# Four-layer cross-attention with narrow and wide heads over eight batches

A Trainium2 kernel in raw Bass, and a series of changes to it. Each change is traced through the code, then its result is given.

The kernel runs 32 jobs, one per layer and batch; layers 0 and 3 are narrow (RMS norm, sixteen heads of 8) and layers 1 and 2 are wide (sixteen heads of 64, with a column bias). Each job has two halves, numbered `o = 2 * n + h`, and every compute engine walks the same list of halves as a software pipeline. PE makes queries, scores, transposes, weighted values and output projections in eight PSUM banks. DVE, ACT and Pool form a softmax with its maximum subtracted and split fp32 operands into high and low parts, and DVE and ACT copy PSUM out. Rings such as `probs` and `probsT` hold three halves, and counting semaphores alone order the engines and the loads.

## The inputs

The reference program's inputs, by name, type and shape:

~~~text
x: float32 [8, 128, 128]
ctx_2048: float32 [8, 128, 256]
mask_S_fk1: float32 [128]
mask_S_fk0: float32 [128]
L0_xattn_wq: float32 [128, 128]
L0_xattn_wk: float32 [256, 32]
L0_xattn_wv: float32 [256, 32]
L0_xattn_wo: float32 [128, 128]
L0_xattn_norm_w: float32 [128]
L1_xattn_Wq: float32 [128, 1024]
L1_xattn_Wk: float32 [256, 1024]
L1_xattn_Wv: float32 [256, 1024]
L1_xattn_Wo: float32 [1024, 128]
L1_xattn_bo: float32 [128]
L1_xattn_token_indices_A: int32 [2]
L1_xattn_token_indices_B: int32 [2]
L2_xattn_Wq: float32 [128, 1024]
L2_xattn_Wk: float32 [256, 1024]
L2_xattn_Wv: float32 [256, 1024]
L2_xattn_Wo: float32 [1024, 128]
L2_xattn_bo: float32 [128]
L2_xattn_token_indices_A: int32 [2]
L2_xattn_token_indices_B: int32 [2]
L3_xattn_wq: float32 [128, 128]
L3_xattn_wk: float32 [256, 32]
L3_xattn_wv: float32 [256, 32]
L3_xattn_wo: float32 [128, 128]
L3_xattn_norm_w: float32 [128]
~~~

## The kernel

This version passes the check below.

~~~python
from contextlib import ExitStack
import numpy as np
import concourse.bass as bass
from concourse import mybir
ALU = mybir.AluOpType
ACT = mybir.ActivationFunctionType
F32 = mybir.dt.float32
F32R = mybir.dt.float32r
I32 = mybir.dt.int32
P = 128
B, T, C = 8, 128, 128
S, CT = 128, 256
HEADS = 16
WIDE_D, NARROW_D = 64, 8
KV_HEADS = 4
REP = HEADS // KV_HEADS
INNER = HEADS * WIDE_D
SUPPRESS = 20.0
NARROW_SCALE = float(1.0 / np.sqrt(np.float32(NARROW_D)))
EPS = 1e-5
CC = CT // P
IC = INNER // P
BANK = 512
PAIRS = B // 2
PAIR = 2 * S
NARROW = (0, 3)
LAYER_MASKS = 2 * 2
HUGE = 3.0e38
KV_C = KV_HEADS * NARROW_D
PART = KV_HEADS * NARROW_D
STACK = 3 * PART
NQ, NO = 0, 2 * REP * STACK
NARROW_COLS = NO + 2 * C
NK, NV = 0, 2 * CC * STACK
NARROW_KV = NV + 2 * CC * KV_C
PIECE = CC * BANK
WQ, WO = 0, INNER
QO_COLS = INNER + IC * C
ROWS = [(2 * turn + p, l) for turn in range(2) for l in range(4) for p in range(2)]
JOBS = [(l, 2 * p + b) for p, l in ROWS for b in range(2)]
NJOBS = len(JOBS)
NARROW_JOBS = [n for n, (l, b) in enumerate(JOBS) if l in NARROW]
WIDE_ROWS = [(p, l) for p, l in ROWS if l not in NARROW]
NARROW_ROWS = [(p, l) for p, l in ROWS if l in NARROW]
KV_RING = 3
KD_RING = 2
PROBS_RING = 3
PROBST_RING = 3
FILLS = {
    -1: ["kn0.0"],
    0: ["vn0"], 1: ["k0.0", "kn1.0"], 2: ["k0.1", "k0.2"], 3: ["k0.3", "v0.0"], 4: ["vn1", "v0.1"],
    5: ["v0.2", "bias"], 6: ["v0.3", "k1.0"], 7: ["k1.1", "k1.2"],
    8: ["k1.3"], 9: ["v1.0"], 10: ["v1.1", "kn0.3"], 11: ["v1.2", "vn2"], 12: ["v1.3", "k2.0"], 13: ["k2.1"],
    14: ["k2.2"], 15: ["k2.3", "v2.0"], 16: ["v2.1", "k3.0"], 17: ["k3.1"], 18: ["v2.2", "k3.2"], 19: ["v2.3"],
    20: ["k3.3"], 21: ["v3.0"], 22: ["v3.1"], 23: ["v3.2", "kn1.3"],
    24: ["v3.3"], 25: ["k4.0", "kn2.0"], 26: ["k4.1", "vn3"], 27: ["k4.2"], 28: ["k4.3"], 29: ["v4.0", "kn3.0"],
    30: ["v4.1", "v4.2"], 31: ["v4.3"], 32: ["k5.0", "k5.1"], 33: ["k5.2"], 34: ["k5.3", "v5.0"], 35: ["v5.1"],
    36: ["v5.2", "v5.3"], 37: ["k6.0"], 38: ["k6.1", "k6.2"], 39: ["k6.3", "v6.0"],
    41: ["v6.1"], 43: ["kn2.3", "v6.2"], 44: ["v6.3"], 45: ["k7.0"], 46: ["k7.1"], 47: ["k7.2"], 48: ["k7.3"],
    50: ["v7.0"], 52: ["v7.1"], 53: ["kn3.3"], 54: ["v7.2"], 55: ["v7.3"],
}
FILL_ORDER = [name for t in sorted(FILLS) for name in FILLS[t]]
LAST_FILL = max(FILLS)
KN_ORDER = [name for name in FILL_ORDER if name.startswith("kn")]
def fill_bank(name):
    return FILL_ORDER.index(name) % 2
def fill_count(name):
    return FILL_ORDER.index(name) // 2 + 1
def job(n):
    return JOBS[n] if 0 <= n < NJOBS else (None, None)
def is_narrow(n):
    return 0 <= n < NJOBS and JOBS[n][0] in NARROW
def is_wide(n):
    return 0 <= n < NJOBS and JOBS[n][0] not in NARROW
def uses(n, h):
    return sum(2 if is_wide(m) else 1 for m in range(n)) + (h + 1 if is_wide(n) else 1)
def scores_bank(o):
    return "fill" if o >= LAST_FILL + 2 and o % 2 == 1 else "scores"
def previous_scores(o):
    return next((m for m in range(o - 1, -1, -1) if scores_bank(m) == scores_bank(o)), None)
def query_half(n):
    return 2 * n - 3 if n >= 2 and is_narrow(n - 1) else 2 * n - 2
def narrow_index(n):
    return NARROW_JOBS.index(n)
def build(nc, xT, ctxT, narrow_w, narrow_kv, kv_w, qo_w, small, tokens, outT):
    with ExitStack() as ctx:
        def sb(name, shape, dt=F32):
            return ctx.enter_context(nc.sbuf_tensor(name, shape, dt))
        def sem(name):
            return ctx.enter_context(nc.semaphore(name))
        def pair(name):
            return [sem(f"{name}_{i}") for i in range(2)]
        def bank(name):
            return ctx.enter_context(nc.psum_tensor(name, [P, BANK], F32))
        scores_ps = [bank(f"scores_ps{i}") for i in range(2)]
        pt_ps = [bank(f"pt_ps{i}") for i in range(2)]
        fill_ps = [bank(f"fill_ps{i}") for i in range(2)]
        v_ps, q_ps = bank("v_ps"), bank("q_ps")
        banks = {"scores": scores_ps, "fill": fill_ps}
        y_ps, ms_ps = v_ps[:, 0:T], v_ps[:, T:T + 2]
        wn = sb("wn", [P, NARROW_COLS])
        wn_hi = sb("wn_hi", [P, NARROW_KV], F32R)
        wn_lo = sb("wn_lo", [P, NARROW_KV], F32R)
        w_qo = sb("w_qo", [P, 2, QO_COLS])
        w_hi = sb("w_hi", [P, 8, PIECE], F32R)
        w_lo = sb("w_lo", [P, 8, PIECE], F32R)
        smalls = sb("smalls", [P, P + REP + 4 + 2 + 1])
        identity = smalls[:, 0:P]
        rep_mask = smalls[:, P:P + REP]
        vec = smalls[:, P + REP:P + REP + 4]
        mask = smalls[:, P + REP + 4:P + REP + 6]
        key_index = smalls[:, P + REP + 6:]
        tok_i = sb("tok_i", [P, LAYER_MASKS, 2], I32)
        tok_f = sb("tok_f", [P, LAYER_MASKS, 4])
        suppress = sb("suppress", [P, 2])
        col_bias = sb("col_bias", [P, 2, S])
        no_bias = sb("no_bias", [P, 1])
        mean_w = sb("mean_w", [P, P])
        half_power = sb("half_power", [P, 1])
        x = sb("x", [P, B, T])
        x_sq = sb("x_sq", [P, 2, T])
        rms = sb("rms", [P, 2])
        inv_rms = sb("inv_rms", [P, 2])
        c_hi = sb("c_hi", [P, PAIRS, CC, PAIR], F32R)
        c_lo = sb("c_lo", [P, PAIRS, CC, PAIR], F32R)
        kT = sb("kT", [P, KV_RING, IC, PAIR])
        v = sb("v", [P, KV_RING, 2, INNER])
        kn_raw = sb("kn_raw", [P, 2, PAIR])
        kn = sb("kn", [P, 2, PAIR], F32R)
        kd = sb("kd", [P, KD_RING, KV_HEADS, S], F32R)
        vn = sb("vn", [P, B, 2, KV_C])
        v_narrow = sb("v_narrow", [P, 2, KV_HEADS * (PART + NARROW_D)])
        qT = sb("qT", [P, IC, T])
        qn = sb("qn", [P, 2, REP, T], F32R)
        oT = sb("oT", [P, IC, T])
        probs = sb("probs", [P, PROBS_RING, 2, BANK])
        probsT = sb("probsT", [P, PROBST_RING, 2, BANK])
        negmax = sb("negmax", [P, 2, 2, 4])
        rowsum = sb("rowsum", [P, 2, 2, 4])
        inv = sb("inv", [P, 2, 2, 4])
        keys_space = [kT[:, i].rearrange("p c t -> p (c t)") for i in range(KV_RING)]
        values_space = [v[:, i].rearrange("p b i -> p (b i)") for i in range(KV_RING)]
        PIECE_SPACE = [keys_space[1], keys_space[1], keys_space[2], keys_space[2],
                       values_space[1], values_space[1], keys_space[2], keys_space[2]]
        piece_in = [PIECE_SPACE[i][:, i % 2 * PIECE:(i % 2 + 1) * PIECE] for i in range(8)]
        CONTEXT_SPACE = [values_space[0], values_space[0], values_space[2], values_space[2]]
        c_in = [CONTEXT_SPACE[p][:, p % 2 * CC * PAIR:(p % 2 + 1) * CC * PAIR].rearrange("p (c t) -> p c t", c=CC)
                for p in range(PAIRS)]
        wn_in = oT[:].rearrange("p c t -> p (c t)")[:, 0:NARROW_KV]
        scratch = qT[:].rearrange("p c t -> p (c t)")
        diagonals = scratch[:, 0:2 * 2 * S].rearrange("p (j s) -> p j s", j=4)
        hits = sb("hits", [P, 2, 2])
        only_a = sb("only_a", [P, 2])
        tokens_loaded, smalls_loaded, qo_loaded = sem("tokens_loaded"), sem("smalls_loaded"), pair("qo_loaded")
        narrow_q_loaded, narrow_o_loaded, narrow_kv_loaded = (
            sem("narrow_q_loaded"), sem("narrow_o_loaded"), sem("narrow_kv_loaded"))
        x_loaded = [sem(f"x_loaded_{p}") for p in range(2)]
        c_loaded = [sem(f"c_loaded_{p}") for p in range(PAIRS)]
        piece_loaded = [sem(f"piece_loaded_{i}") for i in range(8)]
        narrow_hi, narrow_lo, norms_folded = sem("narrow_hi"), sem("narrow_lo"), sem("norms_folded")
        piece_hi = sem("piece_hi")
        piece_lo = [sem("piece_lo_0"), sem("piece_lo_1"), sem("piece_lo_2")]
        c_rounded, c_split = sem("c_rounded"), sem("c_split")
        rest_rounded, rest_split = sem("rest_rounded"), sem("rest_split")
        ones_made, zeros_made, setup_step, diagonals_made, bias_made = (
            sem("ones_made"), sem("zeros_made"), sem("setup_step"), sem("diagonals_made"), sem("bias_made"))
        sq_ready, rms_out, rms_made = sem("sq_ready"), sem("rms_out"), sem("rms_made")
        fill_full, fill_read = pair("fill_full"), pair("fill_read")
        kn_rounded, kn_split, kd_made, vn_made = sem("kn_rounded"), sem("kn_split"), sem("kd_made"), sem("vn_made")
        q_full, q_read, ms_full = sem("q_full"), sem("q_read"), sem("ms_full")
        qn_hi_made, qn_lo_made = sem("qn_hi_made"), sem("qn_lo_made")
        scores_full, scores_read = pair("scores_full"), pair("scores_read")
        exps_made, inv_made, probs_made = pair("exps_made"), pair("inv_made"), pair("probs_made")
        pt_full, pt_read = pair("pt_full"), pair("pt_read")
        v_full, v_read = sem("v_full"), sem("v_read")
        y_full, y_read = sem("y_full"), sem("y_read")
        out_stored = sem("out_stored")
        HALVES = [(n, h) for n in range(NJOBS + 2) for h in range(2)]
        def valid(o):
            return 0 <= o < 2 * NJOBS
        def scalar_copy(o):
            return valid(o) and is_narrow(o // 2)
        block = ctx.enter_context(nc.Block())
        @block.sync
        def _(sp):
            def piece(i):
                sp.dma_start(piece_in[i], kv_w[:, i]).then_inc(piece_loaded[i], 16)
            def context(p):
                sp.dma_start(c_in[p], ctxT[:, :, p * PAIR:(p + 1) * PAIR]).then_inc(c_loaded[p], 16)
            context(0)
            sp.dma_start(x[:, 0:2], xT[:, 0:2 * T].rearrange("c (b t) -> c b t", b=2)).then_inc(x_loaded[0], 16)
            sp.dma_start(wn[:, NQ:NO], narrow_w[:, NQ:NO]).then_inc(narrow_q_loaded, 16)
            sp.dma_start(smalls[:], small).then_inc(smalls_loaded, 16)
            piece(0)
            piece(1)
            context(1)
            sp.dma_start(wn[:, NO:], narrow_w[:, NO:]).then_inc(narrow_o_loaded, 16)
            piece(2)
            piece(3)
            sp.dma_start(x[:, 2:], xT[:, 2 * T:].rearrange("c (b t) -> c b t", b=B - 2)).then_inc(x_loaded[1], 16)
            sp.dma_start(w_qo[:, 0], qo_w[:, 0]).then_inc(qo_loaded[0], 16)
            piece(4)
            piece(5)
            context(2)
            context(3)
            for i in range(6, 8):
                sp.wait_ge(piece_lo[0], 4)
                piece(i)
            sp.dma_start(w_qo[:, 1], qo_w[:, 1]).then_inc(qo_loaded[1], 16)
            for n in range(NJOBS):
                l, b = job(n)
                if l == 3:
                    sp.wait_ge(y_read, n + 1)
                    sp.dma_start(outT[:, b * T:(b + 1) * T], x[:, b, :]).then_inc(out_stored, 16)
            sp.wait_ge(out_stored, 16 * B)
        @block.gpsimd
        def _(pool):
            def split_context(p):
                if p > 1:
                    pool.wait_ge(c_loaded[p], 16)
                    nc.gpsimd.tensor_copy(c_hi[:, p], c_in[p]).then_inc(rest_rounded, 1)
                pool.wait_ge(rest_rounded, p)
                nc.gpsimd.tensor_tensor(c_lo[:, p], c_in[p], c_hi[:, p].bitcast(F32),
                                        ALU.subtract).then_inc(rest_split, 1)
            def split_keys(name):
                i = KN_ORDER.index(name)
                pool.wait_ge(fill_read[fill_bank(name)], fill_count(name))
                nc.gpsimd.tensor_copy(kn[0:STACK, i % 2], kn_raw[0:STACK, i % 2]).then_inc(kn_rounded, 1)
                pool.wait_ge(kn_rounded, i + 1)
                low = slice(2 * PART, STACK)
                nc.gpsimd.tensor_tensor(kn[low, i % 2], kn_raw[low, i % 2], kn[low, i % 2].bitcast(F32), ALU.subtract
                                        ).then_inc(kn_split, 1)
            def diagonal_keys(n):
                l, b = job(n)
                i, order = narrow_index(n), KN_ORDER.index(f"kn{b // 2}.{l}")
                pool.wait_ge(kn_split, order + 1)
                if i >= KD_RING:
                    pool.wait_ge(scores_full[1], 2 * NARROW_JOBS[i - KD_RING] + 2)
                keys = kn[0:STACK, order % 2, b % 2 * S:(b % 2 + 1) * S].bitcast(F32)
                shape = [STACK, KV_HEADS, S]
                nc.gpsimd.tensor_tensor(kd[0:STACK, i % KD_RING], keys.unsqueeze(1).broadcast_to(shape),
                                        rep_mask[0:STACK].unsqueeze(2).broadcast_to(shape), ALU.mult).then_inc(kd_made, 1)
            def narrow_values(n):
                l, b = job(n)
                i, name = narrow_index(n), f"vn{b // 2}"
                pool.wait_ge(fill_read[fill_bank(name)], fill_count(name))
                if i >= 2:
                    m = NARROW_JOBS[i - 2]
                    pool.wait_ge(v_full, uses(m, 1))
                place = v_narrow[:, i % 2].rearrange("p (g s) -> p g s", g=KV_HEADS)[:, :, 0:NARROW_D]
                values = vn[:, b, NARROW.index(l)].rearrange("p (g d) -> p g d", g=KV_HEADS)
                nc.gpsimd.tensor_copy(place, values).then_inc(vn_made, 1)
            def inverse_root(n):
                pool.wait_ge(rms_out, narrow_index(n) + 1)
                nc.gpsimd.tensor_tensor(inv_rms[:, n % 2:n % 2 + 1], rms[:, n % 2:n % 2 + 1], half_power[:],
                                        ALU.pow).then_inc(rms_made, 1)
            def square(n):
                l, b = job(n)
                if l == 0:
                    pool.wait_ge(x_loaded[0 if b < 2 else 1], 16)
                else:
                    pool.wait_ge(y_read, JOBS.index((2, b)) + 1)
                if narrow_index(n) >= 2:
                    pool.wait_ge(ms_full, narrow_index(n) - 1)
                nc.gpsimd.tensor_tensor(x_sq[:, n % 2, :], x[:, b, :], x[:, b, :], ALU.mult).then_inc(sq_ready, 1)
            def normalise(o, side):
                pool.wait_ge(inv_made[side], o + 1)
                p4 = probs[:, o % PROBS_RING, side, :].rearrange("p (h k) -> p h k", h=4)
                nc.gpsimd.tensor_tensor(
                    p4, p4, inv[:, o % 2, side, :].unsqueeze(2).broadcast_to([P, 4, S]), ALU.mult,
                ).then_inc(probs_made[side], 1)
            def split_piece(i):
                pool.wait_ge(piece_hi, i + 1)
                nc.gpsimd.tensor_tensor(w_lo[:, i], piece_in[i], w_hi[:, i].bitcast(F32),
                                        ALU.subtract).then_inc(piece_lo[1], 1)
            def keys_half(n):
                return {0: None, 1: None, 2: 1}.get(n, 2 * n - 4)
            def half(o):
                if valid(o):
                    normalise(o, 0)
                    normalise(o, 1)
                for n in NARROW_JOBS:
                    if o == 2 * n - 2 and n > 0:
                        inverse_root(n)
                    if o == 2 * n - 4 and n >= 2:
                        square(n)
                    if o == keys_half(n):
                        if job(n)[1] % 2 == 0:
                            split_keys(f"kn{job(n)[1] // 2}.{job(n)[0]}")
                        diagonal_keys(n)
                    if o == 2 * n:
                        narrow_values(n)
                if o in (3, 4):
                    split_piece(o + 1)
                if o == 9:
                    split_context(2)
                if o == 10:
                    split_context(3)
            nc.gpsimd.memset(half_power[:], -0.5)
            nc.gpsimd.memset(mean_w[:], 1.0 / C).then_inc(ones_made, 1)
            nc.gpsimd.memset(v_narrow[:], 0.0).then_inc(zeros_made, 1)
            pool.wait_ge(zeros_made, 1)
            square(0)
            pool.wait_ge(smalls_loaded, 16)
            diagonal_keys(0)
            inverse_root(0)
            square(1)
            diagonal_keys(1)
            split_context(1)
            for n, h in HALVES:
                half(2 * n + h)
        @block.scalar
        def _(act):
            def round_piece(i):
                act.wait_ge(piece_loaded[i], 16)
                nc.scalar.activation(w_hi[:, i], piece_in[i], ACT.Copy).then_inc(piece_hi, 1)
            def fill_out(name):
                bank, count = fill_bank(name), fill_count(name)
                source = fill_ps[bank]
                act.wait_ge(fill_full[bank], count)
                if name.startswith("kn"):
                    i = KN_ORDER.index(name)
                    if i == 0:
                        nc.scalar.activation(kn[0:STACK, 0], source[0:STACK, 0:PAIR], ACT.Copy).then_inc(kn_rounded, 1)
                        return
                    if i >= 2:
                        before = KN_ORDER[i - 2]
                        last = max(n for n, (l, b) in enumerate(JOBS) if f"kn{b // 2}.{l}" == before)
                        act.wait_ge(kd_made, narrow_index(last) + 1)
                    nc.scalar.activation(kn_raw[0:STACK, i % 2], source[0:STACK, 0:PAIR], ACT.Copy).then_inc(fill_read[bank], 1)
                    return
                if name.startswith("vn"):
                    p = int(name[2])
                    nc.scalar.activation(vn[:, 2 * p:2 * p + 2].rearrange("p b l c -> p (b l c)"),
                                         source[:, 0:2 * 2 * KV_C], ACT.Copy).then_inc(fill_read[bank], 1)
                    return
                f, m = int(name[1]), int(name[3])
                if m == 0 and f == 0 and name[0] == "v":
                    act.wait_ge(rest_split, 1)
                if m == 0 and f == 1:
                    act.wait_ge(*((piece_lo[0], 2) if name[0] == "k" else (piece_lo[1], 2)))
                if m == 0 and f == 2:
                    act.wait_ge(*((piece_lo[2], 2) if name[0] == "k" else (rest_split, 3)))
                if name[0] == "k":
                    dst = kT[:, f % KV_RING, 2 * m:2 * m + 2, :].rearrange("p c t -> p (c t)")
                else:
                    dst = v[:, f % KV_RING, m // 2, m % 2 * BANK:(m % 2 + 1) * BANK]
                nc.scalar.activation(dst, source[:], ACT.Copy).then_inc(fill_read[bank], 1)
            def wide_queries(n, h):
                if n == 4:
                    act.wait_ge(bias_made, 1)
                act.wait_ge(q_full, uses(n, h))
                nc.scalar.activation(qT[:, 4 * h:4 * h + 4, :], q_ps[:].rearrange("p (c t) -> p c t", c=4),
                                     ACT.Copy, scale=-WIDE_D ** -0.5).then_inc(q_read, 1)
            def exponentials(o, side):
                act.wait_ge(scores_read[side], o + 1)
                for q in range(4):
                    e = probs[:, o % PROBS_RING, side, q * S:(q + 1) * S]
                    last = nc.scalar.activation(e, e, ACT.Exp, scale=-1.0, bias=negmax[:, o % 2, side, q:q + 1],
                                                accum_out=rowsum[:, o % 2, side, q:q + 1])
                last.then_inc(exps_made[side], 1)
            def half(n, h):
                o = 2 * n + h
                if h == 0 and is_wide(n):
                    wide_queries(n, 1)
                if h == 1 and is_wide(n + 1):
                    wide_queries(n + 1, 0)
                for name in FILLS.get(o - 1, [])[1:]:
                    if name != "bias":
                        fill_out(name)
                if valid(o):
                    exponentials(o, 0)
                if scalar_copy(o - 2):
                    act.wait_ge(pt_full[1], o - 1)
                    nc.scalar.activation(probsT[:, (o - 2) % PROBST_RING, 1, :], pt_ps[1][:], ACT.Copy).then_inc(pt_read[1], 1)
                if valid(o):
                    exponentials(o, 1)
                for name in FILLS.get(o, [])[:1]:
                    fill_out(name)
                if o in (0, 1):
                    round_piece(o + 2)
                if 3 <= o <= 6:
                    round_piece(o + 1)
            act.dma_start(wn_in, narrow_kv).then_inc(narrow_kv_loaded, 16)
            act.dma_start(tok_i[:].rearrange("p l t -> p (l t)"), tokens.broadcast_to([P, 2 * LAYER_MASKS])
                          ).then_inc(tokens_loaded, 16)
            act.wait_ge(c_loaded[0], 16)
            nc.scalar.activation(c_hi[:, 0], c_in[0], ACT.Copy).then_inc(c_rounded, 1)
            fill_out("kn0.0")
            act.wait_ge(narrow_kv_loaded, 16)
            nc.scalar.activation(wn_hi[:], wn_in, ACT.Copy).then_inc(narrow_hi, 1)
            round_piece(0)
            round_piece(1)
            act.wait_ge(c_loaded[1], 16)
            nc.scalar.activation(c_hi[:, 1], c_in[1], ACT.Copy).then_inc(rest_rounded, 1)
            for n, h in HALVES:
                half(n, h)
        @block.vector
        def _(dve):
            steps = [0]
            def setup(ins):
                steps[0] += 1
                ins.then_inc(setup_step, 1)
                dve.wait_ge(setup_step, steps[0])
            def norm_weights(n):
                wq = wn[:, NQ + n * REP * STACK:NQ + (n + 1) * REP * STACK]
                nc.vector.tensor_scalar(wq, wq, vec[:, n:n + 1], None, ALU.mult).then_inc(norms_folded, 1)
            def match_tokens():
                dve.wait_ge(tokens_loaded, 16)
                setup(nc.vector.tensor_copy(tok_f[:, :, 0:2], tok_i[:]))
                setup(nc.vector.tensor_scalar(tok_f[:, :, 2:4], tok_f[:, :, 0:2], float(S), None, ALU.add))
                setup(nc.vector.tensor_scalar(tok_f[:], tok_f[:], key_index, None, ALU.is_equal))
                setup(nc.vector.tensor_reduce(hits[:].rearrange("p l m -> p (l m)"), tok_f[:], mybir.AxisListType.X, ALU.max))
                setup(nc.vector.tensor_scalar(only_a[:], hits[:, :, 1], -1.0, 1.0, ALU.mult, ALU.add))
                setup(nc.vector.tensor_tensor(only_a[:], only_a[:], hits[:, :, 0], ALU.mult))
                for j in range(4):
                    on = hits[:, j, 1:2] if j < 2 else only_a[:, j - 2:j - 1]
                    nc.vector.tensor_scalar(diagonals[:, j, :], identity, on, None, ALU.mult).then_inc(diagonals_made, 1)
            def column_bias():
                bank = fill_bank("bias")
                setup(nc.vector.tensor_scalar(suppress[:], mask, -SUPPRESS * C, SUPPRESS * C, ALU.mult, ALU.add))
                dve.wait_ge(fill_full[bank], fill_count("bias"))
                columns = fill_ps[bank][:].rearrange("p (j s) -> p j s", j=4)
                setup(nc.vector.tensor_scalar(col_bias[:], columns[:, 0:2], suppress[:, 1:2], None, ALU.mult))
                setup(nc.vector.scalar_tensor_tensor(
                    out=col_bias[:], in0=columns[:, 2:4], scalar=suppress[:, 0:1], in1=col_bias[:],
                    op0=ALU.mult, op1=ALU.add))
                dve.sem_inc(fill_read[bank], 1)
                dve.sem_inc(bias_made, 1)
            def split_piece(i):
                dve.wait_ge(piece_hi, i + 1)
                nc.vector.tensor_tensor(w_lo[:, i], piece_in[i], w_hi[:, i].bitcast(F32),
                                        ALU.subtract).then_inc(piece_lo[0 if i < 4 else 2], 1)
            def first_keys_rest():
                dve.wait_ge(kn_rounded, 1)
                low = slice(2 * PART, STACK)
                nc.vector.tensor_tensor(kn[low, 0], fill_ps[fill_bank("kn0.0")][low, 0:PAIR], kn[low, 0].bitcast(F32),
                                        ALU.subtract).then_inc(kn_split, 1)
                dve.wait_ge(kn_split, 1)
                dve.sem_inc(fill_read[fill_bank("kn0.0")], 1)
            def mean_out(n):
                dve.wait_ge(ms_full, narrow_index(n) + 1)
                nc.vector.tensor_scalar(rms[:, n % 2:n % 2 + 1], ms_ps[:, 0:1], EPS, None, ALU.add
                                        ).then_inc(rms_out, 1)
            def narrow_queries(n):
                use = narrow_index(n) + 1
                dve.wait_ge(q_full, uses(n, 0))
                all_parts = qn[0:STACK, n % 2].rearrange("p r t -> p (r t)")
                nc.vector.tensor_scalar(all_parts, q_ps[0:STACK, :], -NARROW_SCALE, None, ALU.mult).then_inc(qn_hi_made, 1)
                dve.wait_ge(qn_hi_made, use)
                low = slice(PART, 2 * PART)
                rest = qn[low, n % 2].rearrange("p r t -> p (r t)")
                nc.vector.scalar_tensor_tensor(
                    out=rest, in0=q_ps[low, :], scalar=-NARROW_SCALE, in1=rest.bitcast(F32),
                    op0=ALU.mult, op1=ALU.subtract).then_inc(qn_lo_made, 1)
                dve.wait_ge(qn_lo_made, use)
                dve.sem_inc(q_read, 1)
            def scores_out(o, side):
                n, h = o // 2, o % 2
                l, b = job(n)
                bias = no_bias[:].broadcast_to([P, S]) if l in NARROW else col_bias[:, l - 1, :]
                scale = inv_rms[:, n % 2:n % 2 + 1] if l in NARROW else 1.0
                if l in NARROW and h == 0 and side == 0:
                    dve.wait_ge(rms_made, narrow_index(n) + 1)
                dve.wait_ge(scores_full[side], o + 1)
                for q in range(4):
                    cols = slice(q * S, (q + 1) * S)
                    last = nc.vector.tensor_tensor_reduce(
                        out=probs[:, o % PROBS_RING, side, cols], in0=banks[scores_bank(o)][side][:, cols], in1=bias, scale=scale,
                        scalar=HUGE, op0=ALU.add, op1=ALU.min, accum_out=negmax[:, o % 2, side, q:q + 1])
                last.then_inc(scores_read[side], 1)
            def inverse_sums(o, side):
                dve.wait_ge(exps_made[side], o + 1)
                nc.vector.reciprocal(inv[:, o % 2, side, :], rowsum[:, o % 2, side, :]).then_inc(inv_made[side], 1)
            def transposes_out(o, side):
                dve.wait_ge(pt_full[side], o + 1)
                nc.vector.tensor_copy(probsT[:, o % PROBST_RING, side, :], pt_ps[side][:]).then_inc(pt_read[side], 1)
            def outputs_out(n, h):
                dve.wait_ge(v_full, uses(n, h))
                if is_narrow(n):
                    nc.vector.tensor_copy(oT[:, 0, :], v_ps[:, 0:T]).then_inc(v_read, 1)
                else:
                    nc.vector.tensor_copy(oT[:, 4 * h:4 * h + 4, :], v_ps[:].rearrange("p (c q) -> p c q", c=4)
                                          ).then_inc(v_read, 1)
            def add_input(n):
                l, b = job(n)
                dve.wait_ge(y_full, n + 1)
                if l in NARROW:
                    ins = nc.vector.tensor_tensor(x[:, b, :], y_ps, x[:, b, :], ALU.add)
                else:
                    ins = nc.vector.scalar_tensor_tensor(out=x[:, b, :], in0=y_ps, scalar=vec[:, l + 1:l + 2],
                                                         in1=x[:, b, :], op0=ALU.add, op1=ALU.add)
                ins.then_inc(y_read, 1)
            def half(n, h):
                o = 2 * n + h
                if h == 1 and n >= 2:
                    add_input(n - 2)
                if h == 1 and is_narrow(n + 1):
                    mean_out(n + 1)
                if valid(o):
                    scores_out(o, 0)
                if valid(o - 1):
                    inverse_sums(o - 1, 1)
                if valid(o):
                    scores_out(o, 1)
                if valid(o - 3) and (h == 0 or is_wide(n - 1)):
                    outputs_out((o - 3) // 2, (o - 3) % 2)
                for m in NARROW_JOBS:
                    if m > 0 and query_half(m) == o - 1:
                        narrow_queries(m)
                if valid(o - 2):
                    transposes_out(o - 2, 0)
                    if not scalar_copy(o - 2):
                        transposes_out(o - 2, 1)
                if o == 0:
                    split_piece(0)
                if valid(o):
                    inverse_sums(o, 0)
                if o in (0, 1, 2):
                    split_piece(o + 1)
                if o == 3:
                    match_tokens()
                if o == 4:
                    norm_weights(1)
                if o == 5:
                    column_bias()
                if o in (6, 7):
                    split_piece(o)
            nc.vector.memset(no_bias[:], 0.0)
            dve.wait_ge(smalls_loaded, 16)
            dve.wait_ge(narrow_q_loaded, 16)
            norm_weights(0)
            first_keys_rest()
            mean_out(0)
            narrow_queries(0)
            dve.wait_ge(c_rounded, 1)
            nc.vector.tensor_tensor(c_lo[:, 0], c_in[0], c_hi[:, 0].bitcast(F32), ALU.subtract).then_inc(c_split, 1)
            dve.wait_ge(narrow_hi, 1)
            nc.vector.tensor_tensor(wn_lo[:], wn_in, wn_hi[:].bitcast(F32), ALU.subtract).then_inc(narrow_lo, 1)
            for n, h in HALVES:
                half(n, h)
        @block.tensor
        def _(pe):
            def three(out, stationary, moving):
                for n, ((a_hi, a_lo), (b_hi, b_lo)) in enumerate(zip(stationary, moving)):
                    nc.tensor.matmul(out, a_hi, b_hi, start=(n == 0), stop=False)
                    nc.tensor.matmul(out, a_lo, b_hi, start=False, stop=False)
                    last = nc.tensor.matmul(out, a_hi, b_lo, start=False, stop=(n == len(moving) - 1))
                return last
            def narrow_parts(first, cols):
                return wn_hi[:, first:first + cols], wn_lo[:, first:first + cols]
            def piece_parts(i, first, cols):
                return w_hi[:, i, first:first + cols], w_lo[:, i, first:first + cols]
            def context_split(p):
                if p == 0:
                    pe.wait_ge(c_split, 1)
                else:
                    pe.wait_ge(rest_split, p)
            def piece_split(i):
                if i < 4:
                    pe.wait_ge(piece_lo[0], i + 1)
                else:
                    pe.wait_ge(piece_lo[i // 2 - 1], i % 2 + 1)
            def project_context(name):
                bank, count = fill_bank(name), fill_count(name)
                out = fill_ps[bank]
                if count > 1:
                    pe.wait_ge(fill_read[bank], count - 1)
                if name == "kn0.0":
                    pe.wait_ge(narrow_kv_loaded, 16)
                    pe.wait_ge(c_loaded[0], 16)
                    for c in range(CC):
                        last = nc.tensor.matmul(out[0:STACK, 0:PAIR], wn_in[:, NK + c * STACK:NK + (c + 1) * STACK], c_in[0][:, c, :],
                                                start=(c == 0), stop=(c == CC - 1))
                elif name == "bias":
                    pe.wait_ge(diagonals_made, 4)
                    last = nc.tensor.matmul(out[:], mean_w[:], diagonals.rearrange("p j s -> p (j s)"), start=True, stop=True)
                elif name.startswith("kn"):
                    p, n = int(name[2]), NARROW.index(int(name[4]))
                    context_split(p)
                    pe.wait_ge(narrow_lo, 1)
                    last = three(out[0:STACK, 0:PAIR], [narrow_parts(NK + (n * CC + c) * STACK, STACK) for c in range(CC)],
                                 [(c_hi[:, p, c, :], c_lo[:, p, c, :]) for c in range(CC)])
                elif name.startswith("vn"):
                    p = int(name[2])
                    context_split(p)
                    pe.wait_ge(narrow_lo, 1)
                    for b in range(2):
                        keys = slice(b * S, (b + 1) * S)
                        last = three(out[:, b * 2 * KV_C:(b + 1) * 2 * KV_C],
                                     [(c_hi[:, p, c, keys], c_lo[:, p, c, keys]) for c in range(CC)],
                                     [narrow_parts(NV + c * 2 * KV_C, 2 * KV_C) for c in range(CC)])
                else:
                    f, m = int(name[1]), int(name[3])
                    p, l = WIDE_ROWS[f]
                    context_split(p)
                    first = 4 * (l - 1)
                    if name[0] == "k":
                        piece_split(first + m // 2)
                        for n in range(2):
                            chunk = 2 * m + n
                            last = three(out[:, n * PAIR:(n + 1) * PAIR],
                                         [piece_parts(first + chunk // 4, c * BANK + chunk % 4 * P, P)
                                          for c in range(CC)],
                                         [(c_hi[:, p, c, :], c_lo[:, p, c, :]) for c in range(CC)])
                    else:
                        b, n = m // 2, m % 2
                        piece_split(first + 2 + n)
                        keys = slice(b * S, (b + 1) * S)
                        last = three(out[:], [(c_hi[:, p, c, keys], c_lo[:, p, c, keys]) for c in range(CC)],
                                     [piece_parts(first + 2 + n, c * BANK, BANK) for c in range(CC)])
                last.then_inc(fill_full[bank], 1)
            def queries(n, h):
                l, b = job(n)
                if n > 0:
                    pe.wait_ge(q_read, uses(n, h) - 1)
                if l in NARROW:
                    if l == 0:
                        pe.wait_ge(x_loaded[0 if b < 2 else 1], 16)
                    else:
                        pe.wait_ge(y_read, JOBS.index((2, b)) + 1)
                        pe.wait_ge(norms_folded, 2)
                    for r in range(REP):
                        first = NQ + (NARROW.index(l) * REP + r) * STACK
                        last = nc.tensor.matmul(q_ps[0:STACK, r * T:(r + 1) * T], wn[:, first:first + STACK], x[:, b, :],
                                                start=True, stop=True)
                    last.then_inc(q_full, 1)
                    return
                pe.wait_ge(qo_loaded[l - 1], 16)
                pe.wait_ge(y_read, JOBS.index((l - 1, b)) + 1)
                for c in range(4):
                    first = WQ + (4 * h + c) * P
                    last = nc.tensor.matmul(q_ps[:, c * T:(c + 1) * T], w_qo[:, l - 1, first:first + P], x[:, b, :],
                                            start=True, stop=True)
                last.then_inc(q_full, 1)
            def mean_squares(n):
                pe.wait_ge(sq_ready, narrow_index(n) + 1)
                if n >= 3:
                    pe.wait_ge(v_read, uses(n - 3, 1))
                if n > 0 and is_narrow(n - 1):
                    pe.wait_ge(rms_out, narrow_index(n - 1) + 1)
                nc.tensor.matmul(ms_ps, x_sq[:, n % 2, :], mean_w[:, 0:2], start=True, stop=True).then_inc(ms_full, 1)
            def scores(n, h):
                o = 2 * n + h
                l, b = job(n)
                out, m = banks[scores_bank(o)], previous_scores(o)
                if m is None and o > 0:
                    for i in range(2):
                        pe.wait_ge(fill_read[i], len(FILL_ORDER[i::2]))
                if m is not None:
                    for side in range(2):
                        pe.wait_ge(scores_read[side], m + 1)
                if l in NARROW:
                    i = narrow_index(n)
                    pe.wait_ge(kd_made, i + 1)
                    pe.wait_ge(qn_lo_made, i + 1)
                    keys = kd[0:STACK, i % KD_RING].rearrange("p g k -> p (g k)")
                    for side in range(2):
                        nc.tensor.matmul(out[side][:], qn[0:STACK, n % 2, 2 * h + side, :], keys, start=True, stop=True
                                         ).then_inc(scores_full[side], 1)
                    return
                pe.wait_ge(q_read, uses(n, h))
                f = WIDE_ROWS.index((b // 2, l))
                for m in (2 * h, 2 * h + 1):
                    pe.wait_ge(fill_read[fill_bank(f"k{f}.{m}")], fill_count(f"k{f}.{m}"))
                for c in range(4):
                    for side in range(2):
                        rows = slice(side * WIDE_D, (side + 1) * WIDE_D)
                        last = nc.tensor.matmul(out[side][:, c * S:(c + 1) * S], qT[rows, 4 * h + c, :],
                                                kT[rows, f % KV_RING, 4 * h + c, b % 2 * S:(b % 2 + 1) * S],
                                                start=True, stop=True)
                        if c == 3:
                            last.then_inc(scores_full[side], 1)
            def transpose_probs(o):
                for side in range(2):
                    pe.wait_ge(probs_made[side], o + 1)
                    if o > 0:
                        pe.wait_ge(pt_read[side], o)
                    for q in range(4):
                        cols = slice(q * S, (q + 1) * S)
                        last = nc.tensor.transpose(pt_ps[side][:, cols], probs[:, o % PROBS_RING, side, cols], identity)
                    last.then_inc(pt_full[side], 1)
            def weighted_values(n, h):
                o = 2 * n + h
                l, b = job(n)
                if l in NARROW and h == 0:
                    return
                if n > 0:
                    pe.wait_ge(v_read, uses(n, h) - 1)
                if n > 0 and (h == 0 or l in NARROW):
                    pe.wait_ge(y_read, n)
                if is_narrow((o + 4) // 2):
                    pe.wait_ge(rms_out, narrow_index((o + 4) // 2) + 1)
                for side in range(2):
                    pe.wait_ge(pt_read[side], o + 1)
                if l in NARROW:
                    i = narrow_index(n)
                    pe.wait_ge(vn_made, i + 1)
                    for g in range(KV_HEADS):
                        for r in range(REP):
                            last = nc.tensor.matmul(v_ps[PART * r:PART * (r + 1), 0:T],
                                                    v_narrow[:, i % 2, PART * g:PART * (g + 1)],
                                                    probsT[:, (o - 1 + r // 2) % PROBST_RING, r % 2, g * T:(g + 1) * T], start=(g == 0),
                                                    stop=(g == KV_HEADS - 1))
                    last.then_inc(v_full, 1)
                    return
                f = WIDE_ROWS.index((b // 2, l))
                name = f"v{f}.{2 * (b % 2) + h}"
                pe.wait_ge(fill_read[fill_bank(name)], fill_count(name))
                for c in range(4):
                    for side in range(2):
                        head = 8 * h + 2 * c + side
                        last = nc.tensor.matmul(
                            v_ps[side * WIDE_D:(side + 1) * WIDE_D, c * T:(c + 1) * T],
                            v[:, f % KV_RING, b % 2, head * WIDE_D:(head + 1) * WIDE_D],
                            probsT[:, o % PROBST_RING, side, c * T:(c + 1) * T], start=True, stop=True)
                last.then_inc(v_full, 1)
            def output_projection(n):
                l, b = job(n)
                pe.wait_ge(v_read, uses(n, 1))
                if n == 0:
                    pe.wait_ge(narrow_o_loaded, 16)
                for c in range(1 if l in NARROW else IC):
                    if l in NARROW:
                        first = NO + NARROW.index(l) * C
                        w = wn[:, first:first + C]
                    else:
                        first = WO + c * C
                        w = w_qo[:, l - 1, first:first + C]
                    last = nc.tensor.matmul(y_ps, w, oT[:, c, :], start=(c == 0),
                                            stop=(c == (1 if l in NARROW else IC) - 1))
                last.then_inc(y_full, 1)
            def half(n, h):
                o = 2 * n + h
                if valid(o):
                    scores(n, h)
                if valid(o - 3) and is_wide((o - 3) // 2):
                    weighted_values((o - 3) // 2, (o - 3) % 2)
                if valid(o - 2):
                    transpose_probs(o - 2)
                if valid(o - 3) and is_narrow((o - 3) // 2):
                    weighted_values((o - 3) // 2, (o - 3) % 2)
                for name in FILLS.get(o, []):
                    project_context(name)
                for m in NARROW_JOBS:
                    if m > 0 and query_half(m) == o:
                        queries(m, 0)
                if is_wide(n + 1):
                    queries(n + 1, h)
                if h == 0 and is_narrow(n + 1):
                    mean_squares(n + 1)
                if h == 0 and n >= 2:
                    output_projection(n - 2)
            def warm_up(count):
                for _ in range(count):
                    nc.tensor.matmul(pt_ps[0][:, 0:T], mean_w[:], mean_w[:], start=True, stop=True)
            pe.wait_ge(ones_made, 1)
            warm_up(9)
            project_context("kn0.0")
            warm_up(2)
            pe.wait_ge(norms_folded, 1)
            queries(0, 0)
            mean_squares(0)
            warm_up(6)
            for n, h in HALVES:
                half(n, h)
def kernel(**inputs):
    from concourse import bacc
    from concourse.bass_utils import run_bass_kernel_spmd
    a = {k: np.ascontiguousarray(x) for k, x in inputs.items()}
    def chunks(w):
        return w.reshape(-1, P, w.shape[1]).transpose(1, 0, 2).reshape(P, -1)
    def narrow_keys(w):
        return chunks(np.tile(w, (1, 3)))
    def narrow_queries(w):
        w = w.reshape(C, KV_HEADS, REP, NARROW_D).transpose(0, 2, 1, 3).reshape(C, REP, PART)
        return np.tile(w, (1, 1, 3)).reshape(C, REP * STACK)
    def narrow_outputs(w):
        return w.reshape(KV_HEADS, REP, NARROW_D, C).transpose(1, 0, 2, 3).reshape(C, C)
    def pieces(w):
        return w.reshape(CC, P, 2, BANK).transpose(1, 2, 0, 3).reshape(P, 2, PIECE)
    narrow_w = np.concatenate([narrow_queries(a[f"L{l}_xattn_wq"]) for l in NARROW]
                              + [narrow_outputs(a[f"L{l}_xattn_wo"]) for l in NARROW], axis=1)
    narrow_kv = np.concatenate(
        [narrow_keys(a[f"L{l}_xattn_wk"]) for l in NARROW]
        + [chunks(np.concatenate([a[f"L{l}_xattn_wv"] for l in NARROW], axis=1))], axis=1)
    kv_w = np.concatenate([pieces(a[f"L{l}_xattn_{w}"]) for l in (1, 2) for w in ("Wk", "Wv")], axis=1)
    qo_w = np.stack([np.concatenate([chunks(a[f"L{l}_xattn_{w}"]) for w in ("Wq", "Wo")], axis=1) for l in (1, 2)],
                    axis=1)
    vectors = [a[name] for name in ("L0_xattn_norm_w", "L3_xattn_norm_w", "L1_xattn_bo", "L2_xattn_bo",
                                    "mask_S_fk1", "mask_S_fk0")]
    tokens = np.concatenate([a[f"L{l}_xattn_token_indices_{m}"] for l in (1, 2) for m in "AB"])[None, :]
    if tokens.dtype.itemsize == 8:
        tokens = tokens.view(np.int32)[:, ::2]
    row = np.arange(P)
    constants = np.concatenate([np.eye(P), row[:, None] // NARROW_D % REP == np.arange(REP)], axis=1)
    arrays = {
        "xT": a["x"].reshape(B * T, C).T,
        "ctxT": a["ctx_2048"].reshape(B * S, CC, P).transpose(2, 1, 0),
        "narrow_w": narrow_w, "narrow_kv": narrow_kv, "kv_w": kv_w, "qo_w": qo_w,
        "small": np.concatenate([constants.astype(np.float32), np.stack(vectors, axis=1),
                                 row[:, None].astype(np.float32)], axis=1),
        "tokens": tokens,
    }
    nc = bacc.Bacc("TRN2", target_bir_lowering=False, num_devices=1)
    arrays = {f"in_{k}": np.ascontiguousarray(x) for k, x in arrays.items()}
    args = [nc.dram_tensor(k, x.shape, mybir.dt.from_np(x.dtype), kind="ExternalInput").ap()
            for k, x in arrays.items()]
    args.append(nc.dram_tensor("outT", (C, B * T), F32, kind="ExternalOutput").ap())
    build(nc, *args)
    r = run_bass_kernel_spmd(nc, [arrays], core_ids=[0])
    return np.ascontiguousarray(r.results[0]["outT"].T).reshape(B, T, C)
~~~

## The check

Each version is built for the chip and then run in the instruction-level simulator with its race detector on. The run must end, and the outputs must be finite and agree with the reference within bounds. A version can fail by a data race (a PSUM bank conflict among them), a semaphore race, a deadlock, NaN or inf, wrong values, a read of memory that it has not written, or a refusal by the build. The simulator fills memory that was never written with NaN and refuses most reads of bytes that still belong to an earlier tile.

## Change 1, to the kernel above

~~~diff
--- before.py
+++ after.py
@@ -153,7 +153,7 @@
         only_a = sb("only_a", [P, 2])
         tokens_loaded, smalls_loaded, qo_loaded = sem("tokens_loaded"), sem("smalls_loaded"), pair("qo_loaded")
         narrow_q_loaded, narrow_o_loaded, narrow_kv_loaded = (
-            sem("narrow_q_loaded"), sem("narrow_o_loaded"), sem("narrow_kv_loaded"))
+            pair("narrow_q_loaded"), sem("narrow_o_loaded"), sem("narrow_kv_loaded"))
         x_loaded = [sem(f"x_loaded_{p}") for p in range(2)]
         c_loaded = [sem(f"c_loaded_{p}") for p in range(PAIRS)]
         piece_loaded = [sem(f"piece_loaded_{i}") for i in range(8)]
@@ -187,14 +187,17 @@
                 sp.dma_start(piece_in[i], kv_w[:, i]).then_inc(piece_loaded[i], 16)
             def context(p):
                 sp.dma_start(c_in[p], ctxT[:, :, p * PAIR:(p + 1) * PAIR]).then_inc(c_loaded[p], 16)
+            def narrow_q(n):
+                cols = slice(NQ + n * REP * STACK, NQ + (n + 1) * REP * STACK)
+                sp.dma_start(wn[:, cols], narrow_w[:, cols]).then_inc(narrow_q_loaded[n], 16)
             context(0)
+            narrow_q(0)
             sp.dma_start(x[:, 0:2], xT[:, 0:2 * T].rearrange("c (b t) -> c b t", b=2)).then_inc(x_loaded[0], 16)
-            sp.dma_start(wn[:, NQ:NO], narrow_w[:, NQ:NO]).then_inc(narrow_q_loaded, 16)
-            sp.dma_start(smalls[:], small).then_inc(smalls_loaded, 16)
             piece(0)
             piece(1)
             context(1)
             sp.dma_start(wn[:, NO:], narrow_w[:, NO:]).then_inc(narrow_o_loaded, 16)
+            narrow_q(1)
             piece(2)
             piece(3)
             sp.dma_start(x[:, 2:], xT[:, 2 * T:].rearrange("c (b t) -> c b t", b=B - 2)).then_inc(x_loaded[1], 16)
@@ -381,14 +384,15 @@
                     round_piece(o + 2)
                 if 3 <= o <= 6:
                     round_piece(o + 1)
+            act.dma_start(smalls[:], small).then_inc(smalls_loaded, 16)
             act.dma_start(wn_in, narrow_kv).then_inc(narrow_kv_loaded, 16)
             act.dma_start(tok_i[:].rearrange("p l t -> p (l t)"), tokens.broadcast_to([P, 2 * LAYER_MASKS])
                           ).then_inc(tokens_loaded, 16)
+            act.wait_ge(narrow_kv_loaded, 16)
+            nc.scalar.activation(wn_hi[:], wn_in, ACT.Copy).then_inc(narrow_hi, 1)
             act.wait_ge(c_loaded[0], 16)
             nc.scalar.activation(c_hi[:, 0], c_in[0], ACT.Copy).then_inc(c_rounded, 1)
             fill_out("kn0.0")
-            act.wait_ge(narrow_kv_loaded, 16)
-            nc.scalar.activation(wn_hi[:], wn_in, ACT.Copy).then_inc(narrow_hi, 1)
             round_piece(0)
             round_piece(1)
             act.wait_ge(c_loaded[1], 16)
@@ -403,6 +407,7 @@
                 ins.then_inc(setup_step, 1)
                 dve.wait_ge(setup_step, steps[0])
             def norm_weights(n):
+                dve.wait_ge(narrow_q_loaded[n], 16)
                 wq = wn[:, NQ + n * REP * STACK:NQ + (n + 1) * REP * STACK]
                 nc.vector.tensor_scalar(wq, wq, vec[:, n:n + 1], None, ALU.mult).then_inc(norms_folded, 1)
             def match_tokens():
@@ -528,15 +533,14 @@
                     split_piece(o)
             nc.vector.memset(no_bias[:], 0.0)
             dve.wait_ge(smalls_loaded, 16)
-            dve.wait_ge(narrow_q_loaded, 16)
             norm_weights(0)
+            dve.wait_ge(narrow_hi, 1)
+            nc.vector.tensor_tensor(wn_lo[:], wn_in, wn_hi[:].bitcast(F32), ALU.subtract).then_inc(narrow_lo, 1)
             first_keys_rest()
             mean_out(0)
             narrow_queries(0)
             dve.wait_ge(c_rounded, 1)
             nc.vector.tensor_tensor(c_lo[:, 0], c_in[0], c_hi[:, 0].bitcast(F32), ALU.subtract).then_inc(c_split, 1)
-            dve.wait_ge(narrow_hi, 1)
-            nc.vector.tensor_tensor(wn_lo[:], wn_in, wn_hi[:].bitcast(F32), ALU.subtract).then_inc(narrow_lo, 1)
             for n, h in HALVES:
                 half(n, h)
         @block.tensor
@@ -700,7 +704,7 @@
                         for r in range(REP):
                             last = nc.tensor.matmul(v_ps[PART * r:PART * (r + 1), 0:T],
                                                     v_narrow[:, i % 2, PART * g:PART * (g + 1)],
-                                                    probsT[:, (o - 1 + r // 2) % PROBST_RING, r % 2, g * T:(g + 1) * T], start=(g == 0),
+                                                    probsT[:, r // 2, r % 2, g * T:(g + 1) * T], start=(g == 0),
                                                     stop=(g == KV_HEADS - 1))
                     last.then_inc(v_full, 1)
                     return
@@ -713,7 +717,7 @@
                         last = nc.tensor.matmul(
                             v_ps[side * WIDE_D:(side + 1) * WIDE_D, c * T:(c + 1) * T],
                             v[:, f % KV_RING, b % 2, head * WIDE_D:(head + 1) * WIDE_D],
-                            probsT[:, o % PROBST_RING, side, c * T:(c + 1) * T], start=True, stop=True)
+                            probsT[:, h, side, c * T:(c + 1) * T], start=True, stop=True)
                 last.then_inc(v_full, 1)
             def output_projection(n):
                 l, b = job(n)
@@ -734,7 +738,7 @@
                 o = 2 * n + h
                 if valid(o):
                     scores(n, h)
-                if valid(o - 3) and is_wide((o - 3) // 2):
+                if valid(o - 3):
                     weighted_values((o - 3) // 2, (o - 3) % 2)
                 if valid(o - 2):
                     transpose_probs(o - 2)
~~~

The change splits the narrow query load by layer, moves the `smalls` load and the `wn_hi`/`wn_lo` split, indexes `probsT` by half in `weighted_values`, and calls it before `transpose_probs`. Two things are to be checked: whether `weighted_values` reads the `probsT` slots that `transposes_out` and the scalar copy wrote for its halves, and whether every reader of `smalls` and `wn` follows the load it needs.

`transposes_out` and the scalar copy store half `o` in slot `o % PROBST_RING`, one of three. The narrow branch now reads slots 0 and 1. Job 0's halves 0 and 1 lie there, but job 1's halves 2 and 3 lie in slots 2 and 0, so job 1 reads wrong slots in PE half 6. DVE and Pool wait for `smalls_loaded`, PE's transposes follow Pool's `probs_made`, and `norm_weights` waits on `narrow_q_loaded[n]`, so the loads hold.

PE half 4 comes before half 6. There `if valid(o - 3):` calls `weighted_values(0, 1)`, and the call under `is_narrow((o - 3) // 2)` still stands after `transpose_probs`, so job 0 is computed twice. The first call raises `v_full` to 1. `outputs_out(0, 1)` waits for `uses(0, 1)`, which is 1, and reads `v_ps[:, 0:T]`.

The second call skips its `v_read` wait because `n > 0` is false, and the first call already met its other waits. Its sixteen matmuls rewrite `v_ps` with nothing ordering them against DVE's read: a bank collision under the Trainium skill's page "PSUM — Partial Sum Buffer".

Verdict: it fails with a data race.

Result: the version failed with a data race.

~~~text
PsumBankConflict: PSUM bank conflict (core 0): DVE READ(v_ps) and the earlier PE WRITE(v_ps) both use PSUM bank 6, partitions 0-31, and nothing orders them: the earlier instruction is PE instruction #165 and engine DVE is only synchronized with PE instructions through #152. Two engines may not access one 2048-byte PSUM bank within the same 32-partition quadrant at the same time, reads included and whether or not their bytes overlap (here partitions 0-31 on PE and 0-127 on DVE): the bank is one single-ported RAM per partition and the hardware does not arbitrate. On trn2 the NEFF runs to completion and NRT reports TRAINIUM_NC_ERROR_TYPE_PSUM_COLLISION (NRT_EXEC_COMPLETED_WITH_ERR, code 1004), a colliding read can return corrupted data and a colliding Activation or DVE write is mostly dropped; measured for every pairing of a PE write, an Activation read or write and a DVE read or write in one block, clean across quadrants and across banks. Order the two with a semaphore wait, or put them on different banks. (neuron-cc's scheduler fences such pairs, in a pass concourse does not run; Tile serializes the accesses to each PSUM bank.)
[cut]
~~~

## Change 2, to the kernel above

~~~diff
--- before.py
+++ after.py
@@ -153,7 +153,7 @@
         only_a = sb("only_a", [P, 2])
         tokens_loaded, smalls_loaded, qo_loaded = sem("tokens_loaded"), sem("smalls_loaded"), pair("qo_loaded")
         narrow_q_loaded, narrow_o_loaded, narrow_kv_loaded = (
-            sem("narrow_q_loaded"), sem("narrow_o_loaded"), sem("narrow_kv_loaded"))
+            pair("narrow_q_loaded"), sem("narrow_o_loaded"), sem("narrow_kv_loaded"))
         x_loaded = [sem(f"x_loaded_{p}") for p in range(2)]
         c_loaded = [sem(f"c_loaded_{p}") for p in range(PAIRS)]
         piece_loaded = [sem(f"piece_loaded_{i}") for i in range(8)]
@@ -187,14 +187,17 @@
                 sp.dma_start(piece_in[i], kv_w[:, i]).then_inc(piece_loaded[i], 16)
             def context(p):
                 sp.dma_start(c_in[p], ctxT[:, :, p * PAIR:(p + 1) * PAIR]).then_inc(c_loaded[p], 16)
+            def narrow_q(n):
+                cols = slice(NQ + n * REP * STACK, NQ + (n + 1) * REP * STACK)
+                sp.dma_start(wn[:, cols], narrow_w[:, cols]).then_inc(narrow_q_loaded[n], 16)
             context(0)
+            narrow_q(0)
             sp.dma_start(x[:, 0:2], xT[:, 0:2 * T].rearrange("c (b t) -> c b t", b=2)).then_inc(x_loaded[0], 16)
-            sp.dma_start(wn[:, NQ:NO], narrow_w[:, NQ:NO]).then_inc(narrow_q_loaded, 16)
-            sp.dma_start(smalls[:], small).then_inc(smalls_loaded, 16)
             piece(0)
             piece(1)
             context(1)
             sp.dma_start(wn[:, NO:], narrow_w[:, NO:]).then_inc(narrow_o_loaded, 16)
+            narrow_q(1)
             piece(2)
             piece(3)
             sp.dma_start(x[:, 2:], xT[:, 2 * T:].rearrange("c (b t) -> c b t", b=B - 2)).then_inc(x_loaded[1], 16)
@@ -381,14 +384,15 @@
                     round_piece(o + 2)
                 if 3 <= o <= 6:
                     round_piece(o + 1)
+            act.dma_start(smalls[:], small).then_inc(smalls_loaded, 16)
             act.dma_start(wn_in, narrow_kv).then_inc(narrow_kv_loaded, 16)
             act.dma_start(tok_i[:].rearrange("p l t -> p (l t)"), tokens.broadcast_to([P, 2 * LAYER_MASKS])
                           ).then_inc(tokens_loaded, 16)
+            act.wait_ge(narrow_kv_loaded, 16)
+            nc.scalar.activation(wn_hi[:], wn_in, ACT.Copy).then_inc(narrow_hi, 1)
             act.wait_ge(c_loaded[0], 16)
             nc.scalar.activation(c_hi[:, 0], c_in[0], ACT.Copy).then_inc(c_rounded, 1)
             fill_out("kn0.0")
-            act.wait_ge(narrow_kv_loaded, 16)
-            nc.scalar.activation(wn_hi[:], wn_in, ACT.Copy).then_inc(narrow_hi, 1)
             round_piece(0)
             round_piece(1)
             act.wait_ge(c_loaded[1], 16)
@@ -403,6 +407,7 @@
                 ins.then_inc(setup_step, 1)
                 dve.wait_ge(setup_step, steps[0])
             def norm_weights(n):
+                dve.wait_ge(narrow_q_loaded[n], 16)
                 wq = wn[:, NQ + n * REP * STACK:NQ + (n + 1) * REP * STACK]
                 nc.vector.tensor_scalar(wq, wq, vec[:, n:n + 1], None, ALU.mult).then_inc(norms_folded, 1)
             def match_tokens():
@@ -528,15 +533,14 @@
                     split_piece(o)
             nc.vector.memset(no_bias[:], 0.0)
             dve.wait_ge(smalls_loaded, 16)
-            dve.wait_ge(narrow_q_loaded, 16)
             norm_weights(0)
+            dve.wait_ge(narrow_hi, 1)
+            nc.vector.tensor_tensor(wn_lo[:], wn_in, wn_hi[:].bitcast(F32), ALU.subtract).then_inc(narrow_lo, 1)
             first_keys_rest()
             mean_out(0)
             narrow_queries(0)
             dve.wait_ge(c_rounded, 1)
             nc.vector.tensor_tensor(c_lo[:, 0], c_in[0], c_hi[:, 0].bitcast(F32), ALU.subtract).then_inc(c_split, 1)
-            dve.wait_ge(narrow_hi, 1)
-            nc.vector.tensor_tensor(wn_lo[:], wn_in, wn_hi[:].bitcast(F32), ALU.subtract).then_inc(narrow_lo, 1)
             for n, h in HALVES:
                 half(n, h)
         @block.tensor
~~~

The change splits the narrow query load into one transfer and semaphore per layer, issues the `smalls` load from the scalar queue, and makes `wn_hi` and `wn_lo` earlier. Two things are to be checked: whether each `norm_weights` call follows the loads of `smalls` and its own columns of `wn`, and whether the new order around `narrow_hi`, `c_rounded` and `first_keys_rest` leaves no cycle of waits.

`REP * STACK` is 384, so `narrow_q(0)` fills columns 0 to 383 of `wn` and `narrow_q(1)` columns 384 to 767, each on its own semaphore. `norm_weights(n)` waits for `narrow_q_loaded[n]` before scaling those 384 columns, and `dve.wait_ge(smalls_loaded, 16)` precedes the first call. PE reads layer 0's weights after `norms_folded` reaches 1 and layer 3's after 2. DVE passes `q_full` for job 0 before the second increment, so the first wait is met by the right one. Pool's own `smalls_loaded` wait covers `rep_mask` and, through `probs_made`, PE's `identity`. Every reader follows its load.

ACT waits for `narrow_kv_loaded` and `c_loaded[0]`, loads with no wait ahead of them, then for `fill_full[0]`. PE's `kn0.0` needs those loads and `ones_made` only. So `narrow_hi`, `c_rounded` and `kn_rounded` rise without DVE. DVE then needs `ms_full` and `q_full`; PE supplies both from `x_loaded[0]`, `norms_folded`, raised before these DVE waits, and `sq_ready`, raised by Pool before it waits on `kn_split`. No circle forms.

Verdict: it passes the check.

Result: the version passed the check.

## Change 3, to the kernel above

~~~diff
--- before.py
+++ after.py
@@ -474,7 +474,7 @@
                 nc.vector.reciprocal(inv[:, o % 2, side, :], rowsum[:, o % 2, side, :]).then_inc(inv_made[side], 1)
             def transposes_out(o, side):
                 dve.wait_ge(pt_full[side], o + 1)
-                nc.vector.tensor_copy(probsT[:, o % PROBST_RING, side, :], pt_ps[side][:]).then_inc(pt_read[side], 1)
+                nc.vector.tensor_copy(probsT[:, o % 2, side, :], pt_ps[side][:]).then_inc(pt_read[side], 1)
             def outputs_out(n, h):
                 dve.wait_ge(v_full, uses(n, h))
                 if is_narrow(n):
@@ -700,7 +700,7 @@
                         for r in range(REP):
                             last = nc.tensor.matmul(v_ps[PART * r:PART * (r + 1), 0:T],
                                                     v_narrow[:, i % 2, PART * g:PART * (g + 1)],
-                                                    probsT[:, (o - 1 + r // 2) % PROBST_RING, r % 2, g * T:(g + 1) * T], start=(g == 0),
+                                                    probsT[:, r // 2, r % 2, g * T:(g + 1) * T], start=(g == 0),
                                                     stop=(g == KV_HEADS - 1))
                     last.then_inc(v_full, 1)
                     return
~~~

The change makes `transposes_out` write `probsT` at `o % 2` and makes the narrow branch of `weighted_values` read it at `r // 2`. Two things are to be checked: whether every `probsT` read, narrow or wide and on either side, names the slot that `transposes_out` or the scalar copy filled for that half, and whether no slot is rewritten before `weighted_values` has read it.

`scalar_copy` is true for narrow halves, so their side 0 goes through `transposes_out` to slot `o % 2`, while side 1 goes through ACT's `probsT[:, (o - 2) % PROBST_RING, 1, :]`, still modulo 3. For job 1, halves 2 and 3, side 0 lies in slots 0 and 1, where `r // 2` looks, but side 1 lies in slots 2 and 0. Wide halves are stored at `o % 2` and read at `o % PROBST_RING`. The narrow mismatch would give wrong values.

In PE half 6, `transpose_probs(4)` precedes `weighted_values(1, 1)`. The transposes raise `pt_full[1]` to 5, and ACT waits for exactly that before writing half 4's side 1 into slot 4 % 3 = 1. Job 1's matmuls with `r = 3` read slot 1, side 1, later in PE's program order, and no ACT wait before the copy counts them. DVE's side 0 is covered, since `outputs_out(1, 1)` waits for `v_full` at 2 before `transposes_out(4, 0)`.

ACT can therefore overwrite the slot under job 1's read. This arises before any wide job, the first being job 4, and before outputs are compared.

Verdict: it fails with a data race.

Result: the version failed with a data race.

~~~text
RaceCondition: Single-core race (core 0)
WRITE(probsT) without proper synchronization with prior op READ(probsT) which is PE instruction #211, but this WRITE is only synchronized with PE instructions through #207.
Prior Instruction I-3287 :  PE Matmult out=[dt.float32@v_ps_set+49152:[[512, 32], [1, 128]]] in=[dt.float32@probsT_set+1536:[[3072, 128], [1, 128]], dt.float32@v_narrow_set+160:[[320, 128], [1, 32]]] start_tensor_calc=True stop_tensor_calc=False tile_size=(128, 32) tile_position=(0, 96) 
Current Instruction I-686 : ACT Activation wait:S[pt_full_1]>=5 out=[dt.float32@probsT_set+1536:[[3072, 128], [1, 512]]] in=[dt.float32@pt_ps1_set:[[512, 128], [1, 512]], 0, 1, 0] func=ActivationFunctionType.Copy  update:S[pt_read_1]++1
~~~
